# A change to a kernel

A Trainium2 kernel in Tile. Each change is traced through the code before it is run; then its result is given, and at the end why.

## The inputs

From the reference program:

~~~python
kernel_name = 'mk_seq_preln_d1_jaxref_r4_9ed6d1'
_drawn_inputs = setup_inputs
def setup_inputs(seed: int=0):
    np.random.seed(seed)
    _w = jnp.asarray
    def _L0_attn_setup():
        import jax, jax.numpy as jnp
        import numpy as np
        DIM = 256
        HEADS = 16
        DIM_HEAD = 64
        DIM_INNER = HEADS * DIM_HEAD
        def rms_norm(x, gamma):
            eps = 1e-12
            norm = jnp.maximum(jnp.linalg.norm(x, axis=-1, keepdims=True), eps)
            return x / norm * x.shape[-1] ** 0.5 * (gamma + 1.0)
        key = jax.random.key(seed)
        k1, k2, k3 = jax.random.split(key, 3)
        x = jax.random.normal(k1, (2, 512, DIM), dtype=jnp.float32)
        gamma = jnp.zeros((DIM,), dtype=jnp.float32)
        w_qkv = jax.random.normal(k2, (DIM, DIM_INNER * 3), dtype=jnp.float32) * DIM ** (-0.5)
        w_out = jax.random.normal(k3, (DIM_INNER, DIM), dtype=jnp.float32) * DIM_INNER ** (-0.5)
        return {'x': x, 'gamma': gamma, 'w_qkv': w_qkv, 'w_out': w_out}
    _L0_attn_in = _L0_attn_setup()
    def _L0_ffn_setup():
        import jax, jax.numpy as jnp
        import numpy as np
        NUM_EXPERTS = 8
        TOP_K = 2
        key = jax.random.key(seed)
        ks = jax.random.split(key, 4)
        B, S, H, F = (4, 1024, 256, 1024)
        x = jax.random.normal(ks[0], (B, S, H), dtype=jnp.float32)
        router_w = jax.random.normal(ks[1], (H, NUM_EXPERTS), dtype=jnp.float32) * 0.02
        w1 = jax.random.normal(ks[2], (H, F), dtype=jnp.float32) * 0.02
        b1 = jnp.zeros((F,), dtype=jnp.float32)
        w2 = jax.random.normal(ks[3], (F, H), dtype=jnp.float32) * 0.02
        b2 = jnp.zeros((H,), dtype=jnp.float32)
        return {'x': x, 'router_w': router_w, 'w1': w1, 'b1': b1, 'w2': w2, 'b2': b2}
    _L0_ffn_in = _L0_ffn_setup()
    _d = {'L0_attn_x': _L0_attn_in['x'], 'L0_attn_gamma': _L0_attn_in['gamma'], 'L0_attn_w_qkv': _L0_attn_in['w_qkv'], 'L0_attn_w_out': _L0_attn_in['w_out'], 'L0_ffn_router_w': _L0_ffn_in['router_w'], 'L0_ffn_w1': _L0_ffn_in['w1'], 'L0_ffn_b1': _L0_ffn_in['b1'], 'L0_ffn_w2': _L0_ffn_in['w2'], 'L0_ffn_b2': _L0_ffn_in['b2']}
    _x0 = _d['L0_attn_x']
    _d['L0_attn_x'] = jax.random.normal(jax.random.fold_in(jax.random.key(seed), 1), (8, 512, 256), dtype=_x0.dtype)
    del _x0
    return _d
def setup_inputs(seed=0):
    import zlib
    import numpy as np
    out = dict(_drawn_inputs(seed))
    spreads = {'L0_attn_gamma': (0.0, 0.416), 'L0_ffn_b1': (0.0, 0.1), 'L0_ffn_b2': (0.0, 0.1)}
    factors = {'L0_ffn_router_w': 8.0}
    for name, (base, spread) in spreads.items():
        noise = np.random.default_rng([zlib.crc32(name.encode()), seed]).standard_normal(out[name].shape)
        drawn = base * np.exp(spread * noise) if base else spread * noise
        out[name] = jnp.asarray(drawn.astype(out[name].dtype))
    for name, factor in factors.items():
        out[name] = (out[name] * factor).astype(out[name].dtype)
    return out
~~~

## The kernel

This version passes the check below.

~~~python
from contextlib import ExitStack
from math import log
import concourse.bass as bass
import concourse.tile as tile
from concourse import mybir
from concourse.bass import ts
from concourse.masks import make_identity
from concourse._compat import with_exitstack
F32 = mybir.dt.float32
F32R = mybir.dt.float32r
F16 = mybir.dt.float16
BF16 = mybir.dt.bfloat16
U32 = mybir.dt.uint32
AF = mybir.ActivationFunctionType
ALU = mybir.AluOpType
AX = mybir.AxisListType
PSUM = bass.MemoryType.PSUM
DRAM = bass.MemoryType.DRAM
HEADS = 16
DH = 64
LN_EPS = 1e-5
NORM_EPS = 1e-12
P = 128
LAG = 6
RING = 2
VW = 130
WARM = 54, 12, 8
EARLY = 6
HLB, HTB = 5, 7
SB = 4
XB = 4
class Ordered:
    def __init__(self, tc, engine, on=False):
        self.tc, self.engine, self.on, self.last = tc, engine, on, None
    def __getattr__(self, name):
        method = getattr(self.engine, name)
        def issue(*args, **kw):
            i = method(*args, **kw)
            if self.on:
                if self.last is not None:
                    self.tc.add_manual_dep(
                        i.ins, self.last.name,
                        mybir.DependencyInfo(
                            mybir.DependencyClass.NoSync, mybir.DependencyReason.DATA
                        ),
                        reason="order",
                    )
            self.last = i.ins
            return i
        return issue
class Core:
    def __init__(self, tc):
        nc = tc.nc
        self.tensor = Ordered(tc, nc.tensor, True)
        self.vector, self.scalar = Ordered(tc, nc.vector), Ordered(tc, nc.scalar)
        self.gpsimd, self.sync = Ordered(tc, nc.gpsimd), Ordered(tc, nc.sync)
    def keep_order(self, on):
        for e in (self.vector, self.scalar, self.gpsimd, self.sync):
            e.on = on
@with_exitstack
def preln_block(
    ctx: ExitStack,
    tc: tile.TileContext,
    x: bass.AP,
    gamma: bass.AP,
    w_qkv: bass.AP,
    w_out: bass.AP,
    router_w: bass.AP,
    w1: bass.AP,
    b1: bass.AP,
    w2: bass.AP,
    b2: bass.AP,
    out: bass.AP,
):
    nc = Core(tc)
    nc.keep_order(True)
    B, S, D = x.shape
    INNER = HEADS * DH
    NE = router_w.shape[1]
    NF = w1.shape[1] // P
    NT = S // P
    NC = D // P
    NP = HEADS // 2
    NTA = B * NT
    const = ctx.enter_context(tc.tile_pool(name="const", bufs=1))
    stat = ctx.enter_context(tc.tile_pool(name="stat", bufs=1))
    tiny = ctx.enter_context(tc.tile_pool(name="tiny", bufs=3))
    stage = ctx.enter_context(tc.tile_pool(name="stage", bufs=SB))
    dram = ctx.enter_context(tc.tile_pool(name="dram", bufs=1, space=DRAM))
    xr = x.rearrange("b (t p) d -> b p t d", p=P)
    outr = out.rearrange("b (t p) d -> b p t d", p=P)
    xs = {}
    def load_x(b, queues=(nc.sync,)):
        xs[b] = const.tile([P, NT, D], F32, tag="x", name=f"x{b}", bufs=XB)
        for i, q in enumerate(queues):
            rows = ts(i, NT // len(queues))
            q.dma_start(out=xs[b][:, rows, :], in_=xr[b][:, rows, :])
    def staged(name, src, eng, shape=(NC, 512)):
        t = stage.tile([P, *shape], F32, tag="stage", name=name)
        eng.dma_start(out=t, in_=src)
        return t
    wqkv_r = w_qkv.rearrange("(c p) f -> p c f", p=P)
    load_x(0, (nc.sync, nc.scalar))
    gam = const.tile([P, NC], F32, name="gam")
    nc.sync.dma_start(out=gam, in_=gamma.rearrange("(c p) -> p c", p=P))
    raw = {}
    for name, off, eng in (
        ("q0", 0, nc.scalar), ("k0", INNER, nc.sync), ("v0", 2 * INNER, nc.sync),
        ("v1", 2 * INNER + 512, nc.sync),
    ):
        t = staged(f"w_{name}", wqkv_r[:, :, off : off + 512], eng)
        raw[name] = [t[:, c, :] for c in range(NC)]
    w_r = const.tile([P, NC, NE], F32, name="w_r")
    b_1 = const.tile([P, NF], F32, name="b_1")
    b_2 = const.tile([P, D], F32, name="b_2")
    def load_small():
        nc.sync.dma_start(out=w_r, in_=router_w.rearrange("(c p) e -> p c e", p=P))
        nc.sync.dma_start(out=b_1, in_=b1.rearrange("(c p) -> p c", p=P))
        nc.sync.dma_start(out=b_2, in_=b2.partition_broadcast(P))
    ident = const.tile([P, P], F32, name="ident")
    make_identity(tc.nc, ident)
    halves = const.tile([P, 2, NT], F32, name="halves")
    nc.vector.memset(halves[:, 0, :], -0.5)
    nc.vector.memset(halves[:, 1, :], 0.5)
    ones = const.tile([P, P], F32, name="ones")
    nc.vector.memset(ones, 1.0)
    gam1 = const.tile([P, NC], F32, name="gam1")
    first = const.tile([P, 1], F32, name="first")
    nc.scalar.activation(first, ones[:, 0:1], AF.Exp)
    wqk = [const.tile([P, NC, 2, INNER], F16, name=f"wqk{i}") for i in range(2)]
    wr = const.tile([P, NC, 2 * NE], F16, name="wr")
    w1s = const.tile([P, 2, NC, NF * P], F16, name="w1s")
    w2s = const.tile([P, 2, NF, D], F16, name="w2s")
    def split(hi, lo, src, f, eng=nc.scalar):
        if eng is nc.scalar:
            eng.activation(hi, src, AF.Copy, scale=f)
        else:
            eng.tensor_scalar(hi, src, f, None, ALU.mult)
        return lambda: nc.vector.scalar_tensor_tensor(lo, src, f, hi, ALU.mult, ALU.subtract)
    sums = {}
    def square(name, col, src, scale=1.0):
        pool, what = (hl_p, "hT") if name in ("qk0", "v") else (stage, "stage")
        junk = pool.tile([P, 1024], BF16, tag=what, name="junk", bufs=HTB if what == "hT" else SB)
        nc.scalar.activation(
            junk[:, 0 : src.shape[-1]], src, AF.Square, scale=scale,
            accum_out=sums[name][:, col[0], col[1] : col[1] + 1],
        )
    def new_sums(name, k, m):
        sums[name] = stat.tile([P, k, m], F32, name=f"sums_{name}")
    def total(name):
        _, k, m = sums[name].shape
        pn = bank("pn")
        nc.tensor.matmul(
            pn[:, 0 : k * m], ones, sums[name].rearrange("p k m -> p (k m)"), start=True, stop=True
        )
        return pn[:, 0 : k * m].rearrange("p (k m) -> p k m", m=m), [
            pn[:, 128 * i : 128 * i + k] for i in range(1, 4)
        ]
    def added(pn):
        nc.vector.tensor_reduce(pn[1][0], pn[0], AX.X, ALU.add)
        return pn[1][0]
    def powers(name, pn):
        v, (n, u, s) = nc.vector, pn[1]
        u, s = u.bitcast(U32), s.bitcast(U32)
        v.tensor_scalar(n, n, 1e-30, 1e36, ALU.max, ALU.min)
        v.tensor_scalar(u, n.bitcast(U32), 23, None, ALU.logical_shift_right)
        v.tensor_scalar(u, u, 3, None, ALU.add)
        v.tensor_scalar(u, u, 1, None, ALU.logical_shift_right)
        v.tensor_scalar(s, u, -1, 202, ALU.mult, ALU.add)
        out = stat.tile([P, n.shape[1]], U32, name=f"s_{name}")
        v.tensor_scalar(out, s, 23, None, ALU.logical_shift_left)
        return out.bitcast(F32), u, s
    def inverses(name, u, s):
        v = nc.vector
        v.tensor_scalar(s, u, 52, None, ALU.add)
        si = stat.tile(list(u.shape), U32, name=f"si_{name}")
        v.tensor_scalar(si, s, 23, None, ALU.logical_shift_left)
        return si.bitcast(F32)
    factors = {}
    def with_gamma(name, s):
        f = stat.tile([P, 2, NC], F32, name=f"f_{name}")
        for i in range(2):
            nc.vector.tensor_scalar(f[:, i, :], gam1, s[:, i : i + 1], None, ALU.mult)
        return f
    def find_qk(half, n2):
        v = nc.vector
        added(n2)
        s, u, z = powers(f"qk{half}", n2)
        factors["qk", half] = with_gamma(f"qk{half}", s)
        def rest():
            ab = stat.tile([P, 2], U32, name=f"ab_{half}")
            w = stat.tile([P, 1], U32, name=f"w_{half}")
            v.tensor_copy(w, u[:, 1:2])
            v.tensor_tensor(z[:, 0:1], u[:, 0:1], w, ALU.add)
            v.tensor_scalar(z[:, 0:1], z[:, 0:1], 101, 254, ALU.add, ALU.min)
            v.tensor_scalar(w, z[:, 0:1], 1, None, ALU.logical_shift_right)
            v.tensor_tensor(u[:, 0:1], z[:, 0:1], w, ALU.subtract)
            v.tensor_scalar(ab[:, 0:1], u[:, 0:1], 23, None, ALU.logical_shift_left)
            v.tensor_scalar(ab[:, 1:2], w, 23, None, ALU.logical_shift_left)
            factors["out", half] = ab.bitcast(F32)
        return rest
    def find_v(n2):
        added(n2)
        s, u, z = powers("v", n2)
        factors["v"] = with_gamma("v", s)
        factors["1/v"] = inverses("v", u, z)
    def find_o(n2):
        added(n2)
        factors["o"], u, z = powers("o", n2)
        si = inverses("o", u, z)
        f = stat.tile([P, 2], F32, name="f_o")
        nc.vector.tensor_tensor(f, si[:, 0:2], factors["1/v"], ALU.mult)
        factors["1/ov"], factors["1/r"] = f, si[:, 2:3]
    def find_w(n2):
        v = nc.vector
        m = added(n2)
        b2 = stat.tile([P, 1], F32, name="b2_w")
        v.tensor_scalar(m, m, 1e34, None, ALU.min)
        v.tensor_scalar(b2, m[:, 1:2], 2.0, None, ALU.mult)
        v.scalar_tensor_tensor(m[:, 1:2], m[:, 0:1], 512.0, b2, ALU.mult, ALU.add)
        s, u, z = powers("w", n2)
        si = inverses("w", u, z)
        f = stat.tile([P, 1], F32, name="f_w")
        v.tensor_tensor(f, si[:, 1:2], si[:, 2:3], ALU.mult)
        factors["w1"], factors["1/w1"] = s[:, 0:1], si[:, 0:1]
        factors["h"], factors["w2"], factors["1/hw2"] = s[:, 1:2], s[:, 2:3], f
    x2d = [dram.tile([P, NT, D], F32, tag=f"x2_{b}", name=f"x2_{b}") for b in range(B - XB)]
    comb = stat.tile([P, B, NT], F32, name="comb")
    with ExitStack() as att:
        work = att.enter_context(tc.tile_pool(name="work", bufs=1))
        e_p = att.enter_context(tc.tile_pool(name="e", bufs=4))
        hl_p = att.enter_context(tc.tile_pool(name="hl", bufs=HLB))
        o_p = att.enter_context(tc.tile_pool(name="o", bufs=2))
        ps_s = att.enter_context(tc.tile_pool(name="ps_s", bufs=2, space=PSUM))
        ps_o = att.enter_context(tc.tile_pool(name="ps_o", bufs=1, space=PSUM))
        ps_m = att.enter_context(tc.tile_pool(name="ps_m", bufs=3, space=PSUM))
        QK = [
            [work.tile([P, 2, S], F16, tag=f"{n}{r}", name=f"{n}{r}") for n in ("QT", "KT")]
            for r in range(RING)
        ]
        VT = [work.tile([P, HEADS, VW], F16, tag=f"VT{r}", name=f"VT{r}") for r in range(NT)]
        for name, off in (("q1", 512), ("k1", INNER + 512)):
            raw[name] = []
            for c in range(NC):
                t = work.tile([P, 512], F32, tag="OT", name=f"w_{name}", bufs=8)
                nc.sync.dma_start(out=t, in_=wqkv_r[:, c, off : off + 512])
                raw[name].append(t)
        for b in range(1, XB):
            load_x(b)
        wv = [work.tile([P, NC, INNER], F16, name=f"wv{i}") for i in range(2)]
        wo = [work.tile([P, NP, D], F16, name=f"wo{i}") for i in range(2)]
        xnT, O, OT, po, hT = {}, {}, {}, {}, {}
        made = {}
        def done(*what):
            made[what] = made.get(what, 0) + 1
        def need(n, *what):
            assert made.get(what, 0) == n, (what, made.get(what))
        def bank(name):
            return ps_m.tile([P, S], F32, tag="pm", name=name)
        def part_qk(n, half, c, cols=slice(0, 512), eng=nc.scalar):
            i = "qk".index(n)
            hi, lo = (w[:, c, i, ts(half, 512)][:, cols] for w in wqk)
            src = raw[f"{n}{half}"][c][:, cols]
            for p in range(cols.start // P, cols.stop // P):
                done("wqk", NP // 2 * half + p)
            return split(hi, lo, src, factors["qk", half][:, i, c : c + 1], eng)
        def squares(name, i, key):
            for c in range(NC):
                square(name, (i, c), raw[key][c], gam1[:, c : c + 1])
        def find(fn, *args):
            pn = total(args[-1])
            return None, lambda: fn(*args[:-1], pn)
        def find_rest(fn, *args):
            pn = total(args[-1])
            return None, lambda: fn(*args[:-1], pn)()
        def split_qk1(n, c):
            part_qk(n, 1, c)()
        def split_wv(c, j):
            cols = ts(j, 512)
            f = factors["v"][:, j, c : c + 1]
            split(wv[0][:, c, cols], wv[1][:, c, cols], raw[f"v{j}"][c], f)()
            done("wv", j)
        raw_o = {}
        def load_wo(j):
            wo_r = w_out.rearrange("(c p) d -> p c d", p=P)
            raw_o[j] = staged(f"w_o{j}", wo_r[:, ts(j, 4), :], nc.sync, (4, D))
        def square_wo(j):
            square("o", (j, 0), raw_o[j].rearrange("p c d -> p (c d)"))
        def square_wr():
            square("o", (2, 0), w_r.rearrange("p c e -> p (c e)"))
        def split_wo(k):
            j, c = divmod(k, 2)
            pairs = slice(2 * k, 2 * k + 2)
            split(
                wo[0][:, pairs, :], wo[1][:, pairs, :], raw_o[j][:, 2 * c : 2 * c + 2, :],
                factors["o"][:, j : j + 1],
            )()
            done("wo", j)
        def split_wr():
            split(wr[:, :, 0:NE], wr[:, :, NE : 2 * NE], w_r, factors["o"][:, 2:3])()
            done("wr")
        norm1, norm2 = {}, {}
        def sums1(b, t):
            if b not in norm1:
                norm1[b] = [tiny.tile([P, NT, 2], F32, tag="mv", name="mv")]
            stats = tiny.tile([P, 6], F32, tag="stats", name="stats")
            nc.vector.bn_stats(stats, xs[b][:, t, :])
            nc.vector.bn_aggr(norm1[b][0][:, t, :], stats)
        def scale1(b):
            g = nc.vector if b == 0 else nc.gpsimd
            mv = norm1[b][0]
            both_p = tiny.tile([P, 2, NT], F32, tag="norm", name="norm")
            g.tensor_scalar(both_p[:, 0, :], mv[:, :, 1], LN_EPS, None, ALU.add)
            g.tensor_scalar(both_p[:, 1, :], mv[:, :, 1], float(D), 1e-30, ALU.mult, ALU.max)
            nc.gpsimd.tensor_tensor(both_p, both_p, halves, ALU.pow)
            nm = tiny.tile([P, NT], F32, tag="nm1", name="nm1")
            g.tensor_scalar(nm, mv[:, :, 0], -1.0, None, ALU.mult)
            rstd, norm = both_p[:, 0, :], both_p[:, 1, :]
            g.tensor_tensor(norm, norm, rstd, ALU.mult)
            g.tensor_scalar(norm, norm, NORM_EPS, float(D) ** -0.5, ALU.max, ALU.mult)
            norm1[b] = [nm, None, norm, rstd]
        def scale1_rest(b):
            norm, rstd = norm1[b][2:]
            nc.vector.reciprocal(norm, norm)
        def scale1_last(b):
            norm, rstd = norm1[b][2:]
            (nc.vector if b == 0 else nc.gpsimd).tensor_tensor(norm, norm, rstd, ALU.mult)
        xn = {}
        def normalize(norm, b, t, tag):
            if t == 0:
                pool, what = (stage, "stage") if (tag, b) != ("x", 0) else (e_p, "e")
                xn[tag, b] = pool.tile([P, NT, D], F32, tag=what, name=f"{tag}{b}")
            nm, _, sc = norm[b][:3]
            done("xn", tag, b)
            c = slice(t, t + 1)
            eng = nc.vector if (tag, b) == ("x", 0) and t >= NT // 2 else nc.gpsimd
            src = (xs if tag == "x" else x2)[b]
            eng.tensor_scalar(
                xn[tag, b][:, t, :], src[:, t, :], nm[:, c], sc[:, c], ALU.add, ALU.mult
            )
        def transpose_rows(b, c):
            if c == 0:
                xnT[b] = work.tile([P, NC, 2, S], F16, tag="xnT", bufs=2, name=f"xnT{b}")
            pt = bank("pt") if b else first_s[:, c, :]
            need(NT, "xn", "x", b)
            for t in range(NT):
                nc.tensor.transpose(pt[:, ts(t, P)], xn["x", b][:, t, ts(c, P)], ident)
            hi, lo = xnT[b][:, c, 0, :], xnT[b][:, c, 1, :]
            return (
                lambda: nc.scalar.copy(hi, pt),
                lambda: (nc.vector.tensor_tensor(lo, pt, hi, ALU.subtract), done("xnT", b)),
            )
        yhl, yT = {}, {}
        def split_y(b, k):
            y = xn["y", b].rearrange("p t d -> p (t d)")
            if k == 0:
                need(NT, "xn", "y", b)
                yhl[b] = stage.tile([P, 2, NT * D], F16, tag="stage", name=f"yhl{b}")
                nc.scalar.copy(yhl[b][:, 0], y)
                return
            hl = yhl.pop(b)
            for i in range(2):
                c = ts(i, NT * D // 2)
                nc.gpsimd.tensor_tensor(hl[:, 1, c], y[:, c], hl[:, 0, c], ALU.subtract)
            yT[b] = work.tile([P, 2, NT, NC, P], F16, tag="xnT", bufs=2, name=f"yT{b}")
            nc.sync.dma_start(
                out=yT[b].rearrange("p i t c q -> p (i t c) q"),
                in_=hl.rearrange("p i s -> p (i s)"),
                transpose=True,
            )
            done("yT", b)
        PARTS = ((0, 0), (1, 0), (0, 1))
        def make_v(b, t, j):
            pm = bank("pv")
            need(NC, "xnT", b)
            need(NC, "wv", j)
            assert b == 0 or made.get(("pv", b - 1), 0) >= 16 * (j + 1)
            k = 0
            for i, m in PARTS:
                for c in range(NC):
                    nc.tensor.matmul(
                        pm, xnT[b][:, c, i, ts(t, P)], wv[m][:, c, ts(j, 512)],
                        start=(k == 0), stop=(k == 3 * NC - 1),
                    )
                    k += 1
            vt = VT[t][:, 8 * j : 8 * j + 8, :]
            src = pm.rearrange("p (h e) -> p h e", e=DH)
            return (
                lambda: nc.scalar.copy(vt[:, :, 0:DH], src),
                lambda: (
                    nc.vector.tensor_tensor(
                        vt[:, :, DH + 2 : VW], src, vt[:, :, 0:DH], ALU.subtract
                    ),
                    done("v", b, j),
                ),
            )
        def project_qk(pair, n):
            b, p = divmod(pair, NP)
            need(NC, "xnT", b)
            need(2 * NC, "wqk", p)
            pm = bank("pqk")
            for k in range(3 * NC):
                c, (i, m) = k % NC, PARTS[k // NC]
                nc.tensor.matmul(
                    pm, wqk[m][:, c, n, ts(p, P)], xnT[b][:, c, i, :],
                    start=(k == 0), stop=(k == 3 * NC - 1),
                )
            dst = QK[pair % RING][n]
            hi, lo = dst[:, 0, :], dst[:, 1, :]
            def high():
                f = factors["out", p // (NP // 2)][:, n : n + 1]
                nc.scalar.activation(hi, pm, AF.Copy, scale=f)
            def low():
                f = factors["out", p // (NP // 2)][:, n : n + 1]
                nc.vector.scalar_tensor_tensor(lo, pm, f, hi, ALU.mult, ALU.subtract)
                done("qk", pair)
            return high, low
        def scores(n):
            pair, t = divmod(n, NT)
            need(2, "qk", pair)
            q, k = QK[pair % RING]
            ps = ps_s.tile([P, 2, S], F32, tag="ps", name="ps")
            for j, (i, m) in enumerate(PARTS):
                for h in range(2):
                    r = ts(h, DH)
                    nc.tensor.matmul(
                        ps[:, h, :], q[r, i, ts(t, P)], k[r, m, :], start=(j == 0), stop=(j == 2)
                    )
            mx = tiny.tile([P, 2], F32, tag="mx", name="mx", bufs=4)
            e = e_p.tile([P, 2, S], F32, tag="e", name="e")
            hl = hl_p.tile([P, 2, 2, S], F16, tag="hl", name="hl")
            hT[n] = hl_p.tile([P, 2, 2, NT, P], F16, tag="hT", name="hT", bufs=HTB)
            def top():
                nc.vector.tensor_reduce(mx, ps, AX.X, ALU.max, negate=True)
            def exp():
                for h in range(2):
                    nc.scalar.activation(e[:, h, :], ps[:, h, :], AF.Exp, bias=mx[:, h : h + 1])
            def high():
                nc.scalar.copy(hl[:, 0], e)
            def low():
                for h in range(2):
                    nc.gpsimd.tensor_tensor(hl[:, 1, h], e[:, h, :], hl[:, 0, h], ALU.subtract)
                nc.sync.dma_start(
                    out=hT[n].rearrange("p i h c q -> p (i h c) q"),
                    in_=hl.rearrange("p i h s -> p (i h s)"),
                    transpose=True,
                )
            return top, exp, high, low
        def weigh(n):
            pair, t = divmod(n, NT)
            b, p = divmod(pair, NP)
            need(NT, "v", b, p // 4)
            done("pv", b)
            if t % 2 == 0:
                po[n // 2] = ps_o.tile([P, 2, 2, DH + 1], F32, tag="po", name="po")
            dst, a = po[n // 2][:, t % 2], hT.pop(n)
            for h in range(2):
                for c in range(NT):
                    v = VT[c][:, 2 * p + h, :]
                    for i, w, m in ((0, v[:, 0 : DH + 1], DH + 1), (0, v[:, DH + 2 : VW], DH),
                                    (1, v[:, 0 : DH + 1], DH + 1)):
                        nc.tensor.matmul(
                            dst[:, h, 0:m], a[:, i, h, c, :], w,
                            start=(t % 2 == 0 and h == 0 and c == 0 and i == 0 and m == DH + 1),
                            stop=(t % 2 == 1 and h == 1 and c == NT - 1 and i == 1),
                            skip_group_check=True,
                        )
        def divide(k):
            pair, t = k // 2, k % 2 * 2
            rden = tiny.tile([P, 2, 2, 1], F32, tag="rden", name="rden")
            nc.vector.reciprocal(rden, po[k][:, :, :, DH : DH + 1])
            if t == 0:
                O[pair] = o_p.tile([P, NT, 2, DH], F32, tag="O", name=f"O{pair}")
            nc.vector.tensor_tensor(
                O[pair][:, t : t + 2], po.pop(k)[:, :, :, 0:DH],
                rden.to_broadcast([P, 2, 2, DH]), ALU.mult,
            )
            done("O", pair)
        def transpose_o(pair):
            need(2, "O", pair)
            pt = bank("pot")
            o = O.pop(pair).rearrange("p t h d -> p t (h d)")
            for t in range(NT):
                nc.tensor.transpose(pt[:, ts(t, P)], o[:, t, :], ident)
            OT[pair] = work.tile([P, 2, S], F16, tag="OT", name=f"OT{pair}", bufs=8)
            hi, lo = OT[pair][:, 0, :], OT[pair][:, 1, :]
            return (
                lambda: nc.scalar.copy(hi, pt),
                lambda: (
                    nc.vector.tensor_tensor(lo, pt, hi, ALU.subtract),
                    done("o", pair // 4),
                ),
            )
        def project(b, half, t):
            pm = bank("pp")
            need(NP // 2, "o", 2 * b + half)
            need(2, "wo", half)
            k = 0
            for i, m in PARTS:
                for p in range(half * NP // 2, (half + 1) * NP // 2):
                    o = OT[b * NP + p]
                    nc.tensor.matmul(
                        pm[:, :D], o[:, i, ts(t, P)], wo[m][:, p, :],
                        start=(k == 0), stop=(k == 3 * NP // 2 - 1),
                    )
                    k += 1
            xt, f = xs[b][:, t, :], factors["1/ov"][:, half : half + 1]
            if half == 0:
                return None, lambda: nc.vector.scalar_tensor_tensor(
                    xt, pm[:, :D], f, xt, ALU.mult, ALU.add
                )
            def add():
                nc.vector.scalar_tensor_tensor(xt, pm[:, :D], f, xt, ALU.mult, ALU.add)
                if t < NT - 1:
                    return
                if b < B - XB:
                    nc.gpsimd.dma_start(out=x2d[b], in_=xs[b])
                else:
                    x2[b] = xs[b]
            return None, add
        def sums2(b, t):
            if b not in norm2:
                norm2[b] = [tiny.tile([P, NT, 2], F32, tag="mv2", name="mv2")]
            stats = tiny.tile([P, 6], F32, tag="stats", name="stats")
            nc.vector.bn_stats(stats, x2[b][:, t, :])
            nc.vector.bn_aggr(norm2[b][0][:, t, :], stats)
        def scale2(b):
            g, mv = nc.gpsimd, norm2[b][0]
            t = tiny.tile([P, 2, NT], F32, tag="pow2", name="pow2")
            g.tensor_scalar(t[:, 0, :], mv[:, :, 1], LN_EPS, None, ALU.add)
            g.tensor_scalar(t[:, 1, :], mv[:, :, 0], -1.0, None, ALU.mult)
            g.tensor_tensor(t[:, 0, :], t[:, 0, :], halves[:, 0, :], ALU.pow)
            norm2[b] = [t[:, 1, :], None, t[:, 0, :]]
        def router_logits(b):
            pl = bank("pl")
            need(1, "yT", b)
            need(1, "wr")
            for t in range(NT):
                dst = pl[:, ts(t, 2 * NE)]
                for c in range(NC):
                    nc.tensor.matmul(
                        dst, yT[b][:, 0, t, c, :], wr[:, c, :],
                        start=(t == 0 and c == 0), stop=False, skip_group_check=True,
                    )
                    nc.tensor.matmul(
                        dst[:, 0:NE], yT[b][:, 1, t, c, :], wr[:, c, 0:NE],
                        start=False, stop=(t == NT - 1 and c == NC - 1), skip_group_check=True,
                    )
            lg = tiny.tile([P, NT, 2 * NE], F32, tag="lg", name="lg")
            lgs[b] = lg
            src, f = pl[:, 0 : NT * 2 * NE], factors["1/r"]
            return lambda: nc.scalar.activation(lg, src, AF.Copy, scale=f), None
        lgs = {}
        def route(b):
            prob = tiny.tile([P, NT, NE], F32, tag="prob", name="prob")
            one = tiny.tile([P, NT, 1], F32, tag="one", name="one")
            best = tiny.tile([P, NT, 8], F32, tag="best", name="best")
            tops, v = best[:, :, 0:2], nc.vector
            ones8 = one.to_broadcast([P, NT, NE])
            def best_of(t):
                v.max(best[:, t, :], prob[:, t, :])
            g = nc.gpsimd
            return [
                lambda: g.tensor_tensor(
                    prob, lgs[b][:, :, 0:NE], lgs[b][:, :, NE : 2 * NE], ALU.add
                ),
                lambda: v.tensor_reduce(one, prob, AX.X, ALU.max),
                lambda: g.tensor_tensor(prob, prob, ones8, ALU.subtract),
                lambda: nc.scalar.activation(prob, prob, AF.Exp),
                lambda: v.tensor_reduce(one, prob, AX.X, ALU.add),
                lambda: v.reciprocal(one, one),
                lambda: g.tensor_tensor(prob, prob, ones8, ALU.mult),
                lambda: [best_of(t) for t in range(NT)],
                lambda: v.tensor_reduce(one, tops, AX.X, ALU.add),
                lambda: v.reciprocal(one, one),
                lambda: g.tensor_tensor(tops, tops, one.to_broadcast([P, NT, 2]), ALU.mult),
                lambda: v.tensor_reduce(comb[:, b, :], tops, AX.X, ALU.add),
            ]
        routes = {}
        def route_step(b, k):
            if k == 0:
                routes[b] = route(b)
            routes[b][k]()
        def both(fn, *args):
            for part in fn(*args) or ():
                if part is not None:
                    part()
        cold = hl_p.tile([P, 256], F16, tag="hT", name="cold", bufs=HTB)
        nc.gpsimd.memset(cold, 0.0)
        warm = ps_s.tile([P, 2, S], F32, tag="ps", name="warm")
        first_s = ps_s.tile([P, 2, S], F32, tag="ps", name="first_s")
        def warm_up(n):
            for i in range(n):
                nc.tensor.matmul(warm[:, 0, 0:256], cold[:, 0:P], cold, start=True, stop=True)
        warm_up(WARM[0])
        for r in range(NT):
            nc.gpsimd.memset(VT[r][:, :, DH : DH + 2], 1.0)
        for t in range(NT):
            sums1(0, t)
        nc.vector.tensor_scalar_add(gam1, gam, 1.0)
        scale1(0)
        for name, k, m in (("qk0", 2, NC), ("v", 2, NC), ("qk1", 2, NC), ("o", 3, 1), ("w", 3, 2)):
            new_sums(name, k, m)
        for i in range(2):
            squares("qk0", i, "qk"[i] + "0")
        scale1_rest(0)
        scale1_last(0)
        for t in range(NT):
            normalize(norm1, 0, t, "x")
        rest = find_qk(0, total("qk0"))
        parts = [transpose_rows(0, c) for c in range(NC)]
        warm_up(WARM[1])
        for high, _ in parts:
            high()
        cols = slice(0, P)
        for _, low in parts:
            low()
        wq, wk = [[part_qk(n, 0, c, cols) for c in range(NC)] for n in "qk"]
        cols = slice(P, 2 * P)
        next_lows = [part_qk(n, 0, c, cols) for n in "qk" for c in range(NC)]
        for low in wq:
            low()
        rest()
        for low in wk:
            low()
        squares("v", 0, "v0")
        pairs = [project_qk(0, n) for n in range(2)]
        warm_up(WARM[2])
        for high, low in pairs:
            high()
            low()
        squares("v", 1, "v1")
        for low in next_lows:
            low()
        cols = slice(2 * P, 4 * P)
        last_lows = [part_qk(n, 0, c, cols) for n in "qk" for c in range(NC)]
        lows = []
        def start_v():
            find_v(total("v"))
        def take_last():
            for low in last_lows:
                low()
        NS = B * NP * NT
        units = {}
        def at(step, pos, fn, *args):
            step += pos == "d"
            units.setdefault((step, pos), []).append((fn, args))
        def square_w(n, j):
            i = (0, 2)[n - 1]
            t = raw_w[n, j].rearrange("p c d -> p (c d)")
            square("w", (i, j), t)
        def square_b1():
            square("w", (1, 0), b_1)
            nc.vector.memset(sums["w"][:, 1, 1:2], 0.0)
        raw_w = {}
        def load_w(n, j):
            if n == 1:
                src = w1.rearrange("(c p) f -> p c f", p=P)[:, :, ts(j, 512)]
                raw_w[n, j] = staged(f"w_1{j}", src, nc.sync)
            else:
                src = w2.rearrange("(c p) d -> p c d", p=P)[:, ts(j, 4), :]
                raw_w[n, j] = staged(f"w_2{j}", src, nc.sync, (4, D))
        def split_w(n, j, i):
            t = raw_w[n, j]
            if n == 1:
                cols = ts(j, 512)
                split(w1s[:, 0, i, cols], w1s[:, 1, i, cols], t[:, i, :], factors["w1"])()
            else:
                r, q = slice(4 * j + 2 * i, 4 * j + 2 * i + 2), slice(2 * i, 2 * i + 2)
                split(w2s[:, 0, r, :], w2s[:, 1, r, :], t[:, q, :], factors["w2"])()
        for c in range(NC):
            at(0, "e", split_wv, c, 0)
            at(1, "e", split_wv, c, 1)
            at(4, "e", split_qk1, "q", c)
            at(5, "e", split_qk1, "k", c)
        at(-1, "d", start_v)
        at(0, "d", take_last)
        for i in range(2):
            at(i, "d", squares, "qk1", i, "qk"[i] + "1")
        at(3, "b", find_rest, find_qk, 1, "qk1")
        at(2, "d", load_small)
        for j in range(2):
            at(3 + j, "d", load_wo, j)
            at(5 + j, "d", square_wo, j)
        at(5, "d", square_wr)
        at(10, "b", find, find_o, "o")
        at(11, "d", split_wr)
        for k in range(4):
            at((11, 12, 14, 16)[k], "e", split_wo, k)
        for n in (1, 2):
            for j in range(2):
                at(16 + 4 * n + 2 * j, "d", load_w, n, j)
                at(20 + 4 * n + 2 * j, "d", square_w, n, j)
                at(26 + 16 * n + 8 * j, "d", load_w, n, j)
                for i in range(2):
                    at(30 + 16 * n + 8 * j + 4 * i, "e", split_w, n, j, i)
        at(31, "d", square_b1)
        at(44, "b", find, find_w, "w")
        for b in range(B):
            s0 = 16 * b
            for p in range(NP):
                at(s0 + 2 * p - 2, "a", project_qk, b * NP + p, 0)
                at(s0 + 2 * p - 2, "a", project_qk, b * NP + p, 1)
                if (b, p) != (B - 1, NP - 1):
                    at(s0 + 2 * p + 1 + LAG // 2 + 1, "b", transpose_o, b * NP + p)
            for t in range(NT):
                at(s0 + 13 + 2 * t, "a", project, b, 0, t)
                at(s0 + 3 + 2 * t if b else (5, 5, 7, 9)[t], "a", make_v, b, t, 1)
                at(s0 - 5 + 2 * t if b else (1, 1, 1, 2)[t], "a", make_v, b, t, 0)
            if b + 1 < B:
                at(s0 - 5 if b else 5, "d", scale1_rest, b + 1)
                at(s0 - 4 if b else 5, "d", scale1_last, b + 1)
                for t in range(NT):
                    at(s0 + 21 + 2 * t, "a", project, b, 1, t)
                    at(s0 - 9 + t // 2 if b else 2 + t // 2, "d", sums1, b + 1, t)
                    at(s0 + (1 + t if b else 6 + t // 2), "d", normalize, norm1, b + 1, t, "x")
                at(s0 - 6 if b else 4, "d", scale1, b + 1)
                if b + XB < B:
                    at(s0 + 33, "d", load_x, b + XB)
                for c in range(NC):
                    at(s0 + (6 if b else 8) + 2 * c, "b", transpose_rows, b + 1, c)
        del units[-2, "a"]
        def run(step, pos):
            later = []
            for fn, args in units.pop((step, pos), []):
                parts = fn(*args)
                if parts and pos in "ab":
                    later.append(parts)
            return later
        def finish(later):
            for parts in later:
                for part in parts:
                    if part is not None:
                        part()
        order = [*range(B - XB, B), *range(B - XB)]
        x2, hs, res, wide = {}, {}, {}, {}
        def load_x2(b):
            x2[b] = hl_p.tile([P, NT, D], F32, tag="hT", name=f"x2s_{b}", bufs=HTB)
            nc.sync.dma_start(out=x2[b], in_=x2d[b])
        def make_y(b):
            return [
                *[(sums2, b, t) for t in range(NT)], (scale2, b),
                *[(normalize, norm2, b, t, "y") for t in range(NT)],
                (split_y, b, 0), (split_y, b, 1),
            ]
        def expand(j, f):
            b = order[j]
            if j % 2:
                if f % 2 == 0:
                    wide[b, f // 2] = work.tile(
                        [P, 2, 2, S], F16, tag=f"VT{f // 2}", name=f"h{b}_{f}"
                    )
                t = wide[b, f // 2][:, f % 2]
            elif f < NT:
                t = work.tile([P, 2, S], F16, tag=f"{('QT', 'KT')[f % 2]}{f // 2}", name=f"h{b}_{f}")
            else:
                t = work.tile([P, 2, S], F16, tag="OT", name=f"h{b}_{f}", bufs=8)
            hs[b, f] = t[:, 0, :], t[:, 1, :]
            ph = ps_s.tile([P, 2, S], F32, tag="ps", name="ph")[:, 0, :]
            k = 0
            for i, m in PARTS:
                for c in range(NC):
                    nc.tensor.matmul(
                        ph, w1s[:, m, c, ts(f, P)], yT[b][:, i, :, c, :],
                        start=(k == 0), stop=(k == 3 * NC - 1),
                    )
                    k += 1
            h = e_p.tile([P, S], F32, tag="e", name="h")
            hi, lo = hs[b, f]
            def gelu():
                nc.scalar.activation(
                    h, ph, AF.Gelu_apprx_tanh, bias=b_1[:, f : f + 1], scale=factors["1/w1"]
                )
                nc.scalar.activation(hi, h, AF.Copy, scale=factors["h"])
            return gelu, lambda: nc.vector.scalar_tensor_tensor(
                lo, h, factors["h"], hi, ALU.mult, ALU.subtract
            )
        def contract(j, t):
            b = order[j]
            if t == 0:
                res[b] = hl_p.tile([P, NT, D], F32, tag="hl", name=f"res{b}")
            pf = bank("pf")
            k = 0
            for f in range(NF):
                for i, m in PARTS:
                    nc.tensor.matmul(
                        pf[:, :D], hs[b, f][i][:, ts(t, P)], w2s[:, m, f, :],
                        start=(k == 0), stop=(k == 3 * NF - 1),
                    )
                    k += 1
            r = res[b][:, t, :]
            nc.vector.scalar_tensor_tensor(
                r, pf[:, :D], factors["1/hw2"], b_2, ALU.mult, ALU.add
            )
            nc.vector.scalar_tensor_tensor(
                r, r, comb[:, b, t : t + 1], x2[b][:, t, :], ALU.mult, ALU.add
            )
            nc.sync.dma_start(out=outr[b][:, t, :], in_=r)
        ND = NS // 2
        r0, r1 = order[:2]
        for k, item in enumerate(make_y(r0)):
            at(ND - 18 + (0, 0, 1, 1, 2, 3, 4, 5, 6, 7, 8)[k], "d", *item)
        at(ND - 7, "b", router_logits, r0)
        for k in range(12):
            at(ND - 6 + (0, 1, 2, 3, 4, 4, 5, 6, 6, 6, 7, 8)[k], "d", route_step, r0, k)
        for k, item in enumerate(make_y(r1)):
            at(ND - 12 + k if k < 9 else ND - 9 + k, "d", *item)
        for f in range(EARLY):
            at(ND + f // 2, "a", expand, 0, f)
        def take_lows():
            for low in lows:
                low()
            lows.clear()
        def take_highs(groups):
            for high, low in groups:
                if high is not None:
                    high()
                if low is not None:
                    lows.append(low)
        for d in range(ND + LAG // 2 + 1):
            steps = [scores(n) for n in (2 * d, 2 * d + 1)] if d < ND else []
            for top, _, _, _ in steps:
                top()
            take_lows()
            run(d, "d")
            groups = run(d, "a")
            for _, exp, _, _ in steps:
                exp()
            run(d, "e")
            take_highs(groups)
            take_lows()
            for _, _, high, low in steps:
                high()
                low()
            w = 2 * d - LAG
            if 0 <= w < NS:
                weigh(w)
                weigh(w + 1)
                divide(w // 2)
            take_highs(run(d, "b"))
            run(d, "z")
        take_lows()
        assert not units, units
        beside = {}
        def put(j, i, *item):
            beside.setdefault((j, i), []).append(item)
        for t in range(NT):
            put(1, t, both, project, B - 1, 1, t)
        for j in range(1, B):
            b = order[j]
            if j + 1 < B:
                for k, item in enumerate(make_y(order[j + 1])):
                    if j == 1:
                        put(j, (0, 0, 1, 1, 2, 3, 3, 4, 4, 5, 6)[k], *item)
                    else:
                        put(j - (k < 9), (5, 5, 6, 6, 7, 8, 8, 9, 9, 1, 2)[k], *item)
            if j + 3 < B and order[j + 3] < B - XB:
                put(j, 11, load_x2, order[j + 3])
            put(j, 0, both, router_logits, b)
            for k in range(12):
                put(j, min(k + 1, 11), route_step, b, k)
        nc.scalar.activation(first, ones[:, 0:1], AF.Gelu_apprx_tanh)
        later = expand(0, EARLY)
        both(transpose_o, B * NP - 1)
        finish([later])
        def step(at, fn, *args):
            fn(*args)
            for item in beside.pop(at, []):
                item[0](*item[1:])
        for j in range(B + 1):
            for k in range(NT):
                for f in (2 * k, 2 * k + 1) if j < B else ():
                    if j or f > EARLY:
                        step((j, 3 * k + f % 2), both, expand, j, f)
                if j > 0:
                    step((j, 3 * k + 2), contract, j - 1, k)
        assert not beside, beside
_INS = [
    "L0_attn_x", "L0_attn_gamma", "L0_attn_w_qkv", "L0_attn_w_out", "L0_ffn_router_w",
    "L0_ffn_w1", "L0_ffn_b1", "L0_ffn_w2", "L0_ffn_b2",
]
_OUTS = [((8, 512, 256), "float32")]
def kernel(**inputs):
    import numpy as _np
    import concourse.bacc as _bacc
    import concourse.tile as _tile
    from concourse import mybir as _mybir
    from concourse.bass_utils import run_bass_kernel_spmd as _run
    nc = _bacc.Bacc("TRN2", target_bir_lowering=False, num_devices=1)
    arrays, args = {}, []
    for name in _INS:
        a = _np.ascontiguousarray(inputs[name])
        arrays[f"in_{name}_dram"] = a
        args.append(
            nc.dram_tensor(
                f"in_{name}_dram", a.shape, _mybir.dt.from_np(a.dtype), kind="ExternalInput"
            ).ap()
        )
    for i, (shape, dtype) in enumerate(_OUTS):
        dt = _mybir.dt.from_np(_np.dtype(dtype))
        args.append(nc.dram_tensor(f"out_{i}_dram", shape, dt, kind="ExternalOutput").ap())
    with _tile.TileContext(nc, schedule_with_timeline_sim=True) as tc:
        preln_block(tc, *args)
    r = _run(nc, [arrays], core_ids=[0])
    got = tuple(r.results[0][f"out_{i}_dram"] for i in range(len(_OUTS)))
    return got[0]
~~~

## The check

Each version is built for the chip and then run in the instruction-level simulator with its race detector on. The run must end, and the outputs must be finite and agree with the reference within bounds. A version can fail by a data race, a semaphore race, a deadlock, NaN or inf, wrong values, a read of memory that it has not written, or a refusal by the build. The simulator fills memory that was never written with NaN and refuses most reads of bytes that still belong to an earlier tile. Tile gives a tile its slot at its first write; tiles of one tag take their slots in the order in which the code first writes them, while other ready work may be reordered; a deadlock over slots is found when the kernel is built.

## Change 1, to the kernel above

~~~diff
--- before.py
+++ after.py
@@ -180,7 +180,7 @@
     def with_gamma(name, s):
         f = stat.tile([P, 2, NC], F32, name=f"f_{name}")
         for i in range(2):
-            nc.vector.tensor_scalar(f[:, i, :], gam1, s[:, i : i + 1], None, ALU.mult)
+            nc.scalar.activation(f[:, i, :], gam1, AF.Copy, scale=s[:, i : i + 1])
         return f
     def find_qk(half, n2):
         v = nc.vector
@@ -264,8 +264,8 @@
             for p in range(cols.start // P, cols.stop // P):
                 done("wqk", NP // 2 * half + p)
             return split(hi, lo, src, factors["qk", half][:, i, c : c + 1], eng)
-        def squares(name, i, key):
-            for c in range(NC):
+        def squares(name, i, key, chunks=range(NC)):
+            for c in chunks:
                 square(name, (i, c), raw[key][c], gam1[:, c : c + 1])
         def find(fn, *args):
             pn = total(args[-1])
@@ -610,6 +610,7 @@
         rest = find_qk(0, total("qk0"))
         parts = [transpose_rows(0, c) for c in range(NC)]
         warm_up(WARM[1])
+        squares("v", 0, "v0", [0])
         for high, _ in parts:
             high()
         cols = slice(0, P)
@@ -623,13 +624,15 @@
         rest()
         for low in wk:
             low()
-        squares("v", 0, "v0")
+        squares("v", 0, "v0", [1])
+        squares("v", 1, "v1", [0])
         pairs = [project_qk(0, n) for n in range(2)]
         warm_up(WARM[2])
         for high, low in pairs:
             high()
             low()
-        squares("v", 1, "v1")
+        squares("v", 1, "v1", [1])
+        squares("qk1", 0, "q1", [0])
         for low in next_lows:
             low()
         cols = slice(2 * P, 4 * P)
@@ -670,13 +673,14 @@
                 split(w2s[:, 0, r, :], w2s[:, 1, r, :], t[:, q, :], factors["w2"])()
         for c in range(NC):
             at(0, "e", split_wv, c, 0)
-            at(1, "e", split_wv, c, 1)
+            at(2 + c, "e", split_wv, c, 1)
             at(4, "e", split_qk1, "q", c)
             at(5, "e", split_qk1, "k", c)
+        at(-1, "d", take_last)
         at(-1, "d", start_v)
-        at(0, "d", take_last)
-        for i in range(2):
-            at(i, "d", squares, "qk1", i, "qk"[i] + "1")
+        at(-1, "d", squares, "qk1", 0, "q1", [1])
+        at(0, "d", squares, "qk1", 1, "k1", [0])
+        at(1, "d", squares, "qk1", 1, "k1", [1])
         at(3, "b", find_rest, find_qk, 1, "qk1")
         at(2, "d", load_small)
         for j in range(2):
@@ -708,17 +712,17 @@
                 at(s0 + 3 + 2 * t if b else (5, 5, 7, 9)[t], "a", make_v, b, t, 1)
                 at(s0 - 5 + 2 * t if b else (1, 1, 1, 2)[t], "a", make_v, b, t, 0)
             if b + 1 < B:
-                at(s0 - 5 if b else 5, "d", scale1_rest, b + 1)
-                at(s0 - 4 if b else 5, "d", scale1_last, b + 1)
+                at(s0 - 5 if b else 4, "d", scale1_rest, b + 1)
+                at(s0 - 4 if b else 4, "d", scale1_last, b + 1)
                 for t in range(NT):
                     at(s0 + 21 + 2 * t, "a", project, b, 1, t)
-                    at(s0 - 9 + t // 2 if b else 2 + t // 2, "d", sums1, b + 1, t)
-                    at(s0 + (1 + t if b else 6 + t // 2), "d", normalize, norm1, b + 1, t, "x")
-                at(s0 - 6 if b else 4, "d", scale1, b + 1)
+                    at(s0 - 9 + t // 2 if b else 1 + t // 2, "d", sums1, b + 1, t)
+                    at(s0 + (1 + t if b else 5 + t // 2), "d", normalize, norm1, b + 1, t, "x")
+                at(s0 - 6 if b else 3, "d", scale1, b + 1)
                 if b + XB < B:
                     at(s0 + 33, "d", load_x, b + XB)
                 for c in range(NC):
-                    at(s0 + (6 if b else 8) + 2 * c, "b", transpose_rows, b + 1, c)
+                    at(s0 + (6 + 2 * c if b else 8 + c), "b", transpose_rows, b + 1, c)
         del units[-2, "a"]
         def run(step, pos):
             later = []
~~~

### Trace

1. The diff, hunk by hunk.
 - `with_gamma`: two VectorE multiplies into `f` become two ScalarE Copies with a `[P, 1]` scale. It touches pool `stat`, `gam1` and `s`.
 - `squares`: gains `chunks=range(NC)`. Its callers choose columns of `sums[name]`, and a `junk` tile per call.
 - Prologue: the v0 square of chunk 0 moves ahead of the `high()` copies.
 - Prologue: v0 chunk 1 and v1 chunk 0 come before `project_qk`. v1 chunk 1 and q1 chunk 0 come after the pairs, before `next_lows` run and before `last_lows` is built.
 - Units: `split_wv(c, 1)` goes to steps 2 and 3, `take_last` moves ahead of `start_v`, and the remaining qk1 squares are spread.
 - Block 1 layer norm: `sums1`, `scale1`, `scale1_rest`, `scale1_last` and `normalize` move one step earlier. The second `transpose_rows` goes from step 10 to 9.

2. `with_gamma` first. The new `nc.scalar.activation(f[:, i, :], gam1, AF.Copy, scale=s[:, i : i + 1])` reads `gam1` `[128, 2]` and an fp32 view of the SBUF tile `s_{name}`. The Trainium skill's ScalarE page allows scale as a per-partition pointer operand. The writer of `s` is the `logical_shift_left` line in `powers`, on VectorE, on the same tile. Tile tracks that dependency across engines. The writer of `gam1` is `nc.vector.tensor_scalar_add(gam1, gam, 1.0)`, issued before. Legal and ordered.

3. Does every column of `sums` still get written before its `total`?
 - "v": (0,0) and (0,1) from v0 `[0]` and `[1]`; (1,0) and (1,1) from v1 `[0]` and `[1]`. All are issued before `start_v`.
 - "qk1": (0,0) in the prologue. The "d" position adds one to the step, so (0,1) falls in unit (0,"d"), (1,0) in (1,"d") and (1,1) in (2,"d"). `find_rest` is at (3,"b").
 No column is missing or read early.

4. Where does each `junk` live? `pool, what = (hl_p, "hT") if name in ("qk0", "v") else (stage, "stage")`. For "v" it is tag `hT` with 7 slots. `cold` holds one until `warm_up(WARM[2])`; each junk has one accessor and frees its slot when that square ends. The v squares therefore always find a slot.

5. For "qk1" the tag is `stage` with `bufs=SB`, and `SB = 4`. Question: is a `stage` slot free at the new `squares("qk1", 0, "q1", [0])`? The earlier tiles of the tag, in code order, come from the loop `("q0", ...), ("k0", ...), ("v0", ...), ("v1", ...)` through `staged`: four tiles in four slots. `normalize` for ("x", 0) takes `e_p`, tag "e", so it is not among them. The raw q1 and k1 tiles are in `work`, tag "OT". The junk is the fifth `stage` tile, and it needs one of the four to be released.

6. A release waits for all accessors of the tile. The accessors of each that are issued after the new square are:
 - q0: the `next_lows` VectorE halves; then `last_lows = [part_qk(n, 0, c, cols) ...]` with `cols = slice(2 * P, 4 * P)`, whose `split` issues `eng.activation(hi, src, AF.Copy, scale=f)` on ScalarE over `raw["q0"][c][:, 256:512]`; then the VectorE halves in `take_last`.
 - k0: the same, with n = "k".
 - v0: `split_wv(c, 0)` at (0,"e"), a ScalarE activation reading `raw["v0"][c]` and a VectorE subtract.
 - v1: `split_wv(c, 1)`, now at (2,"e") and (3,"e").
 All four tiles have a ScalarE reader later in the code than the square.

7. Can those readers overtake the square? `nc.keep_order(True)` sets `on` for the scalar wrapper, so each ScalarE instruction gets `add_manual_dep(i.ins, self.last.name, ...)` on the one before it. `square` issues through `nc.scalar.activation`; `split` defaults to `eng=nc.scalar`, the same wrapped object. The chain runs: v1 chunk 1 square, q1 chunk 0 square, then the four `last_lows` activations, then everything later. Reordering of other ready work cannot lift `last_lows` over the square, because the edge forbids it.

8. The cycle, then:
 - the q1 square needs a `stage` slot;
 - the earliest candidates, q0 and k0, need the `last_lows` activations;
 - the first of those must follow the q1 square on ScalarE;
 - v0 and v1 need `split_wv`, later still on the same chain.
 No other engine can break it, since the missing accessors are themselves behind the square.

9. The old placement for comparison: qk1 chunks for q1 were in unit (1,"d"), registered after `take_last` in the same unit. By then the last accessors of q0 and k0 had been issued, so two slots could come free. The later three qk1 squares keep such an order, as `take_last` is registered first in (0,"d"). Only the prologue call is ahead of it.

10. Could `raw["q0"]` be served by something other than the staged tile? `raw[name] = [t[:, c, :] for c in range(NC)]` views the `stage` tile directly, so no copy frees it. The diff leaves both `SB = 4` and the tag choice in `square` as they were. The finding stands.

11. Remaining places, briefly. `split_wv(c, 1)` at (2,"e") and (3,"e") gives `done("wv", 1)` twice before the first `make_v(0, t, 1)` at (5,"a"), so `need(NC, "wv", 1)` holds. For block 1, `sums1` runs in (2,"d") and (3,"d"), `scale1` in (4,"d"), `scale1_rest` then `scale1_last` in (5,"d"), `normalize` in (6,"d") and (7,"d"), and `transpose_rows` at (8,"b") and (9,"b"), so `need(NT, "xn", "x", 1)` is met. `start_v` after `take_last` only reorders VectorE work. `ps_m` sees one transpose bank per step there, out of three.

12. Weighing: the only fault is the `stage` slot cycle, and it holds on every schedule because the wrapper's order edges and the four occupied slots fix it. It would be met while the build allocates slots, before any simulated value or race. The forecast is a deadlock over the `stage` tag at `squares("qk1", 0, "q1", [0])`.

Verdict before the run: it deadlocks (chance of passing: 3 in 100).

### Result

The version deadlocked.

~~~text
DeadlockException: Deadlock detected!
Tile junk_352 (needed by I-353, InstActivation from kernel.py::38) is waiting for a slot of tag 'stage' of pool 'stage' (bufs=4); all of that tag's slots are held by w_k0_76, w_q0_74, w_v0_78, w_v1_80.
Tile ps_442 (needed by I-443, InstMatmult from kernel.py::38) is waiting for a slot of tag 'ps' (without tag= or offset=, a tile's tag is its name) of pool 'ps_s' (bufs=2); all of that tag's slots are held by ps_362, ps_373.
If the tiles on a line above must be live at the same time, raise bufs= for their tag or give some of them another tag.
  line 906, in kernel: with _tile.TileContext(nc, schedule_with_timeline_sim=True) as tc:
~~~

## Trying a fix

Step 8 found this cycle. `junk_352` is the prologue square of q1 chunk 0; `w_k0_76`, `w_q0_74`, `w_v0_78` and `w_v1_80` are its four `stage` holders. The repair must issue that square behind `take_last`. The waiting `ps_442` follows, since `exp` queues on ScalarE.

~~~diff
--- before.py
+++ after.py
@@ -633,5 +633,4 @@
             low()
         squares("v", 1, "v1", [1])
-        squares("qk1", 0, "q1", [0])
         for low in next_lows:
             low()
@@ -679,5 +678,5 @@
         at(-1, "d", take_last)
         at(-1, "d", start_v)
-        at(-1, "d", squares, "qk1", 0, "q1", [1])
+        at(-1, "d", squares, "qk1", 0, "q1")
         at(0, "d", squares, "qk1", 1, "k1", [0])
         at(1, "d", squares, "qk1", 1, "k1", [1])
~~~

Both q1 squares now follow `take_last` in unit (0,"d"), so q0 and k0 have had their last accessors and give up two `stage` slots. All four qk1 columns are still written before `total` at (3,"b"). Later the tag holds at most w_o0, w_o1, the block 1 `xn` and one `junk`: four of four. The chief risk is a second fault among the earlier layer-norm units, hidden until now; none was found by count. Chance of passing: 90 in 100.

The patched version passed the check.

The run confirms that issuing both q1 squares behind `take_last` leaves no deadlock, race or wrong value; the patched version was not run on a chip. This cures the fault and gives up only the prologue place of q1 chunk 0. The cause's "The repair must issue that square behind `take_last`" is too strict: another tag with a free slot, such as `hT`, also breaks the cycle. The layer-norm hunk passed only with the others.

## Why change 1 failed

A tile that needs a slot of a full tag waits until one holder has had its last accessor. If every holder still has an accessor that a forced engine order puts behind the waiting instruction, the slot never comes. The rule rests on slot allocation at first write and on the manual edges of `Ordered`. Before change 1 the qk1 squares came after `take_last`, which ends the use of q0 and k0.

On a chip. The build stops while the instructions are being ordered, so no program exists and nothing reaches a chip.

The trace in hindsight. Steps 5 to 8 decided it, and the message and the patched version bear them out.

Step 11 is false in "one transpose bank per step there": step 9 has two, since `transpose_o` of pair 2 falls at 2·2 + 5 = 9 beside `transpose_rows` for c = 1 of block 1. Two of the three `ps_m` slots still fit.

The trace did not foresee the `ps` line, which is a consequence. The pass of the patched version settles for the check that the other moved squares and the block 1 steps are sound together.

To carry over. When a call that allocates a scratch tile is moved earlier under forced per-engine order, list the tiles then holding its tag. If they fill it, check that at least one can have all its remaining accessors run without waiting for that call, whether through the engine order or through data from an instruction behind it.
